# A change to a kernel

A Trainium2 kernel in raw Bass. Each change is traced through the code before it is run; then its result is given, and at the end why.

## The inputs

From the reference program:

~~~python
kernel_name = 'mk_gnn_resnorm_d4_gnn_r32_19a5b2'
~~~

The reference program's inputs, by name, type and shape:

~~~text
x: float32 [50000, 96]
src: int32 [25000]
dst: int32 [25000]
edge_attr_32: float32 [25000, 32]
L0_gnn_W1: float32 [96, 96]
L0_gnn_b1: float32 [96]
L0_gnn_W2: float32 [96, 96]
L0_gnn_b2: float32 [96]
L2_gnn_W1_msg: float32 [96, 96]
L2_gnn_W1_edge: float32 [32, 96]
L2_gnn_W1_root: float32 [96, 96]
L2_gnn_b1: float32 [96]
L2_gnn_W2_msg: float32 [96, 96]
L2_gnn_W2_edge: float32 [32, 96]
L2_gnn_W2_root: float32 [96, 96]
L2_gnn_b2: float32 [96]
L3_gnn_w2: float32 [2, 96, 96]
L3_gnn_b2: float32 [96]
L3_gnn_w3: float32 [3, 96, 96]
L3_gnn_b3: float32 [96]
L3_gnn_w4: float32 [4, 96, 96]
L3_gnn_b4: float32 [96]
L3_gnn_attn_w: float32 [288, 3]
L3_gnn_attn_b: float32 [3]
L3_gnn_fus_w: float32 [288, 96]
L3_gnn_fus_b: float32 [96]
L3_gnn_bn_gamma: float32 [96]
L3_gnn_bn_beta: float32 [96]
~~~

## The kernel

This version passes the check below. Parts that the changes do not touch are left out, as marked.

~~~python
import concourse.bass as bass
from concourse import mybir
from contextlib import ExitStack
F32 = mybir.dt.float32
F16 = mybir.dt.float16
BF16 = mybir.dt.bfloat16
I32 = mybir.dt.int32
U8 = mybir.dt.uint8
ALU = mybir.AluOpType
ACT = mybir.ActivationFunctionType
AX = mybir.AxisListType
N, E, C, DE = 50000, 25000, 96, 32
P = 128
Q = 4
GRP = P * Q
GROUPS = -(-E // GRP)
TILES = -(-N // GRP)
EP, NP = GROUPS * GRP, TILES * GRP
R = 7
# ... lines 20 to 25 stand in the diff
KEEP = 1.0 - ALPHA
EPS = 1e-5
BIG = 3.0e38
FAR = 1 << 17
IDX = GROUPS * Q
def build(nc, t):
    ctx = ExitStack()
    with ctx:
        sb = lambda n, s, d=F32: ctx.enter_context(nc.sbuf_tensor(n, s, d))
        pb = lambda n: ctx.enter_context(nc.psum_tensor(n, [P, 512], F32))
        sem = lambda n: ctx.enter_context(nc.semaphore(n))
        dram = lambda n, s: nc.dram_tensor(n, s, F32, kind="Internal").ap()
        aug = dram("aug", (NP, TW))
        hop_tab = dram("hop_tab", (NP + 2 * EP, C))
        x2_tab = dram("x2_tab", (NP, C))
        c1_tab = dram("c1_tab", (NP, C))
        x3_tab = dram("x3_tab", (NP, C))
        u3_tab = dram("u3_tab", (NP, C))
# ... lines 44 to 50 stand in the diff
        keep = sb("keep", [P, EP], U8)
        src_i = sb("src_i", [P, IDX], I32)
        dst_i = sb("dst_i", [P, IDX], I32)
        put_i = sb("put_i", [P, IDX], I32)
        hop_i = [sb("hopa_i", [P, IDX], I32), sb("hopb_i", [P, IDX], I32)]
        q_i = sb("q_i", [P, IDX], I32)
        sd_in = sb("sd_in", [P, IDX])
        w_hop = sb("w_hop", [P, IDX])
        w_out = sb("w_out", [P, IDX])
# ... lines 60 to 62 left out
        G = sb("G", [P, R, Q * TW])
        sc = sb("sc", [P, 3, GRP])
        eps_col = sb("eps_col", [P, 1])
        tmp = sb("tmp", [P, 2, QC])
# ... lines 67 to 70 left out
        def carve(at, cols, parts=P):
# ... lines 72 to 74 left out
        ps = ctx.enter_context(nc.psum_tensor("ps", [P, 8, 512], F32))
        bank = [ps[:, b, :] for b in range(8)]
        pin, pout, pmm = bank[0:3], bank[3:6], bank[6:8]
# ... lines 78 to 81 left out
        put = [sem(f"put{j}") for j in range(R)]
# ... lines 83 to 87 left out
        scanned = sem("scanned")
        tout = sem("tout")
        done = sem("done")
        freed = sem("freed")
        keeps = sem("keeps")
        pool_turn = sem("pool_turn")
        wr = [sem(f"wr{j}") for j in range(R)]
        ld = [sem(f"ld{j}") for j in range(R)]
        st = [sem(f"st{j}") for j in range(R)]
        def ge(eng, s, v):
            if isinstance(v, int) and v <= 0:
                return
            eng.wait_ge(s, v)
# ... lines 101 to 103 left out
            def step(self, ins):
                ins.then_inc(self.s, 1)
                self.n += 1
                self.eng.wait_ge(self.s, self.at + self.n)
# ... lines 108 to 112 left out
        def loop(eng, n, body, name=None, steps=0, first=True):
            at = chain_at[name] if name else 0
# ... lines 115 to 128 left out
        def barrier(eng, name):
            k = barriers["n"].get(name, 0) + 1
            barriers["n"][name] = k
            eng.drain().then_inc(bar, 1)
            eng.wait_ge(bar, 5 * k)
        S3, GAP3 = [0, 1, 0, 1, 0, 1, 2], [3, 3, 2, 2, 2, 2, 7]
        S2, GAP2 = [0, 1, 0, 1, 0, 1, 0], [1, 3, 2, 2, 2, 2, 2]
        def rows(tab, i, j, base=0, w=None):
            part = tab[bass.ds(i * (R * GRP) + (j * GRP + base), GRP), :]
            if w is not None:
                part = part[:, w[0]:w[1]]
            return part.rearrange("(p q) c -> p q c", p=P)
        def at(i, j, w, n=None, off=0):
            return bass.ds(i * (R * w) + (j * w + off), n or w)
        def v3(ap, w=C):
            return ap.rearrange("p (q c) -> p q c", c=w)
        def spread(ap):
            return ap.unsqueeze(2).to_broadcast([P, Q, C])
        SUM0, DSTS, HOP1, HOP2, HOPL, MAX1, MAX2, CHEB1, CHEB2, CHEB3 = 0, 1, 2, 3, 17, 18, 19, 20, 21, 22
        ROUNDS = (HOPL - HOP2) // 2
        def scans(k):
            return k if isinstance(k, int) and k <= DSTS else k - 1
        SCATTERS = (SUM0, HOPL, MAX1, MAX2, CHEB3)
# ... lines 152 to 156 left out
        def pipeline(eng, n, stages, name=None, steps=0, peel=True):
            top = max(lag for lag, _ in stages)
            base = chain_at[name] if name else 0
            per = steps
# ... lines 161 to 191 left out
        LD, LD_ALL = bases([("keep", 1, GI), ("gin", 2, TI), ("appnp", 2, TI), ("max1", 1, GI), ("conv1", 2, TI),
                            ("max2", 1, GI), ("conv2", 3, TI), ("cheb3", 1, GI), ("attend", 2, TI), ("norm", 2, TI)])
        ST, ST_ALL = bases([("gin", 2, TI), ("appnp", 1, TI), ("conv1", 1, TI), ("conv2", 2, TI), ("attend", 1, TI),
                            ("norm", 1, TI)])
        WR, WR_ALL = bases([("hops", 1, GI * HOPS), ("cheb1", 2, GI), ("cheb2", 2, GI)])
        PUT, PUT_ALL = bases([(k, Q, GI) for k in SCATTERS])
        def ring(start, cols, n=R, parts=P):
            return [carve(start + s * cols, cols, parts) for s in range(n)], start + n * cols
# ... lines 200 to 231 left out
        late0 = o
        d_x, o = ring(o, QC)
        d_z, o = ring(o, QC)
        d_w, o = ring(o, QC)
        d_t, o = ring(o, GRP, 3)
        d_y, o = ring(o, QC)
        d_s, o = ring(o, 4 * Q)
# ... lines 239 to 268 stand in the diff
            "gin": "summed turned copied mixed1 relued mixed2 used centred squared reduced rooted final",
# ... lines 270 to 283 stand in the diff
        block = ctx.enter_context(nc.Block())
        @block.sync
        def _(sp):
            sp.dma_start(src_i[:, :], t["src"].rearrange("(t p q) -> p t q", p=P, q=Q)).then_inc(setup_ld, 16)
            sp.dma_start(dst_i[:, :], t["dst"][1:EP + 1].rearrange("(t p q) -> p t q", p=P, q=Q)).then_inc(setup_ld, 16)
            sp.dma_start(put_i[:, :], t["dst"][2:EP + 2].rearrange("(t p q) -> p t q", p=P, q=Q)).then_inc(setup_ld, 16)
# ... lines 290 to 293 left out
            def load_dst(i, j, ch):
                ge(sp, keeps, cnt(i, j) - R + 1)
                sp.dma_start(keep_ld[j].bitcast(I32)[0:C, :], t["dst"][bass.ds(i * (R * GRP) + j * GRP, GRP + 1)].partition_broadcast(C)).then_inc(ld[j], 16)
# ... lines 297 to 304 left out
            def dense(ph, loads, stores, per=1):
                def load(i, j, ch):
                    ge(sp, dsem[ph, "used"], per * (cnt(i, j) - R + 1))
                    for dst, src, w in loads:
                        sp.dma_start(v3(dst[j], w), rows(src, i, j)).then_inc(ld[j], 16)
                def store(i, j, ch):
                    ge(sp, dsem[ph, "final"], cnt(i, j) + 1)
                    for src, dst, w in stores:
                        sp.dma_start(rows(dst, i, j), v3(src[j], w)).then_inc(st[j], 16)
                pipeline(sp, TI, [(0, load), (R, store)])
                for j in range(R):
                    sp.wait_ge(st[j], ST[ph] + 16 * len(stores) * TI)
                barrier(sp, "sp")
            dense("gin", [(gin_x, t["x"], C), (gin_z, agg_tab, C)], [(gin_o, hop_tab, C), (gin_a, aug, TW)])
            barrier(sp, "sp")
            def hop_store(k, h, parity):
# ... lines 321 to 329 left out
                sp.sem_inc(table_written, 1)
# ... lines 331 to 336 left out
            sp.dma_start(out_sc_[0], sc_keep_dram).then_inc(one["prep_ld"], 16)
            for n in range(2):
                sp.dma_start(w_mix[n][0:C, :], t[f"conv{n}_msg"]).then_inc(one["prep_ld"], 16)
                sp.dma_start(w_mix[n][C:P, :], t[f"conv{n}_edge"]).then_inc(one["prep_ld"], 16)
                sp.dma_start(w_root[n][0:C, :], t[f"conv{n}_root"]).then_inc(one["prep_ld"], 16)
                sp.dma_start(w_root[n][C:C + 1, :], t[f"conv{n}_b"].rearrange("(o c) -> o c", o=1)).then_inc(one["prep_ld"], 16)
            dense("appnp", [(d_x, hop_tab, C), (d_z, agg_tab, C)], [(d_o, x2_tab, C)])
            for n, (k, ph) in enumerate(((MAX1, "max1"), (MAX2, "max2"))):
# ... lines 345 to 351 stand in the diff
                    sp.wait_ge(one["cleared"], 2)
                pipeline(sp, GI, [(0, load_edges)])
                sp.wait_ge(one["zeroed"], 16 * (TILES + 2 + GROUPS))
                barrier(sp, "sp")
                if n == 0:
# ... lines 357 to 362 stand in the diff
                    sp.dma_start(rows(p_slot, i, j, w=(n * C, n * C + C)), v3(cheb_a[j])).then_inc(wr[j], 16)
                    sp.dma_start(rows(q_tab[n], i, j), v3(cheb_b[j])).then_inc(wr[j], 16)
                with sp.Fori(0, GI) as i:
                    for j in range(R):
                        store_cheb(i, j, None)
                for j in range(R):
# ... lines 369 to 386 stand in the diff
        def _(pl):
            ch = straight(pl, "pool")
            ch.step(nc.gpsimd.memset(ident[:, :], 0.0))
            ch.step(nc.gpsimd.affine_select(out=ident[:, :], in_=ident[:, :], compare_op=ALU.not_equal, fill=1.0,
# ... lines 391 to 397 left out
            pl.sem_inc(one["idents"], 1)
            end_straight(ch, "pool")
            def gather(k, table, w):
                def f(i, j, ch=None):
                    pl.wait_ge(staged, k * GROUPS + cnt(i, j) + 1)
                    pl.sem_inc(pool_turn, 1)
                    for q in range(Q):
                        pl.indirect_dma_start(G[:, j, q * w:q * w + w], None, table,
                                              bass.IndirectOffsetOnAxis(ap=get_st[:, j, q:q + 1], axis=0)).then_inc(got[j], 16)
                return f
            def scatter(k, table, w, src):
                def f(i, j, ch=None):
                    if isinstance(k, int) and k == SUM0:
                        pl.wait_ge(one["zeroed"], 16 * TILES)
# ... lines 412 to 418 stand in the diff
                    for q in range(Q):
                        pl.indirect_dma_start(table, bass.IndirectOffsetOnAxis(ap=put_st[:, j, q:q + 1], axis=0),
                                              src[j][:, q * w:q * w + w], None, bounds_check=NP - 1, oob_is_err=False).then_inc(put[j], 16)
                return f
            def scatter_pass(k, table, w, to, tw, src):
                pipeline(pl, GI, [(0, gather(k, table, w)), (R, scatter(k, to, tw, src))])
                for j in range(R):
                    pl.wait_ge(put[j], PUT[k] + 64 * GI)
                barrier(pl, "pool")
# ... lines 428 to 433 left out
            barrier(pl, "pool")
            barrier(pl, "pool")
            gather_pass(DSTS, aug, TW)
            barrier(pl, "pool")
            gather_pass(HOP1, aug, TW)
            barrier(pl, "pool")
# ... lines 440 to 442 left out
            scatter_pass(HOPL, hop_tab, C, agg_tab, C, out_rows)
            barrier(pl, "pool")
            scatter_pass(MAX1, x2_tab, C, agg_tab, C, out_rows)
# ... lines 446 to 463 stand in the diff
                        pe.wait_ge(before, g + 1)
                    ge(pe, got[j], 64 * (k * GI + i + 1))
# ... lines 466 to 484 stand in the diff
                pe.wait_ge(one["hot"], cnt(i, j) + 1)
                for q in range(Q):
                    row = onehot[q].bitcast(F16).rearrange("p (k n) -> p k n", k=2)
                    for k in range(2):
                        first = isinstance(i, int) and i == 0 and j == 0 and q == 0
                        last = nc.tensor.matmul(pmm[k][0:TILES, :], row[:, k, GRP:GRP + TILES], row[:, k, 0:GRP],
                                                start=first, stop=False, skip_group_check=True)
                last.then_inc(one["histed"], 1)
# ... lines 493 to 503 left out
            for n, d in enumerate((6, 7, 8)):
                for q in range(Q):
                    last = nc.tensor.transpose(bank[3 + n][:, q * TILES:(q + 1) * TILES], deg[d][0:TILES, q::Q], ident[0:TILES, 0:TILES])
            last.then_inc(one["step_pe"], 1)
            barrier(pe, "pe")
            def dturn(ph, src, ready, w=C, k=0):
                def f(i, j, ch):
                    if ready is None:
                        pe.wait_ge(ld[j], LD[ph] + 16 * nload[ph] * (i + 1))
                    else:
                        pe.wait_ge(dsem[ph, ready], cnt(i, j) + 1)
                    ge(pe, dsem[ph, "copied"], cnt(i, j) - GAP3[j] + 1)
                    for q in range(Q):
                        last = nc.tensor.transpose(pin[S3[j]][0:C, q * P:(q + 1) * P], src[j][:, q * C:q * C + C], ident[:, :])
                    last.then_inc(dsem[ph, "turned"], 1)
                return f
            def product(ph, lhs, weights, ready):
                def f(i, j, ch):
                    pe.wait_ge(dsem[ph, ready], cnt(i, j) + 1)
                    ge(pe, dsem[ph, "used"], cnt(i, j) - GAP2[j] + 1)
                    for q in range(Q):
                        last = nc.tensor.matmul(pmm[S2[j]][:, q * C:q * C + C], lhs[S3[j]][0:C + 1, q * P:(q + 1) * P], weights[0:C + 1, :],
                                                start=True, stop=True)
                    last.then_inc(dsem[ph, "mixed2"], 1)
# ... lines 528 to 537 left out
            def scan_pass(k, before=None):
                a, b = turn(k, before=before), turn_back(k)
                with pe.Fori(0, GI) as i:
                    for j in range(R):
                        a(i, j)
                        b(i, j)
# ... lines 544 to 551 left out
            pe.wait_ge(one["prep_ld"], 16 * 10)
            for n, (k, ph) in enumerate(((MAX1, "max1"), (MAX2, "max2"))):
                def mix(i, j, ch):
                    g = n * GROUPS + cnt(i, j)
                    pe.wait_ge(moved, GROUPS + g + 1)
                    pe.wait_ge(ld[j], LD[ph] + 16 * (i + 1))
                    ge(pe, scanned, scans(k) * GROUPS + cnt(i, j) - GAP2[j] + 1)
                    nc.tensor.matmul(pmm[S2[j]][0:C, :], w_mix[n], mix_r[S3[j]][:, :], start=True, stop=True).then_inc(mixed, 1)
                pipeline(pe, GI, [(0, turn(k, extra="max")), (0, mix), (0, turn_back(k))])
                barrier(pe, "pe")
# ... lines 562 to 570 stand in the diff
                    rows_out = C + 1 if kk == 0 else C
                    lhs = wh[0][0:C, (filt_at[n] + m) * (C + 1):(filt_at[n] + m) * (C + 1) + rows_out]
                    nc.tensor.matmul(bank[kk][0:rows_out, col:col + C], lhs, fus[0][0:C, n * C:(n + 1) * C],
                                     start=True, stop=True, skip_group_check=True)
            for kk in range(4):
                who = [n for n, (filt, _) in enumerate(FEATS) if kk in filt]
                rows_out = C + 1 if kk == 0 else C
                for x, n in enumerate(who):
                    s0 = (filt_at[n] + kk) * (C + 1)
                    last = nc.tensor.matmul(bank[4 + kk][0:rows_out, 0:3], wh[0][0:C, s0:s0 + rows_out], att[0][0:C, n * 3:n * 3 + 3],
# ... lines 581 to 613 stand in the diff
                last = nc.tensor.matmul(bank[0][:, n * C:(n + 1) * C], bn_wide[n][0:C, :], ident[0:C, 0:C], start=True, stop=True)
            last.then_inc(one["step_pe"], 1)
            barrier(pe, "pe")
            barrier(pe, "pe")
        @block.scalar
        def _(act):
            def stage(k, idx):
                def f(i, j, ch=None):
                    ge(act, taken, k * GROUPS + cnt(i, j) - R + 1)
                    nc.scalar.copy(get_st[:, j, :], idx[:, at(i, j, Q)]).then_inc(staged, 1)
                return f
            def finish(k, evacuate=True):
                def f(i, j, ch=None):
                    ge(act, put[j], PUT[k] + 64 * i)
                    nc.scalar.copy(put_st[:, j, :], put_i[:, at(i, j, Q)]).then_inc(put_ready, 1)
                    if evacuate:
                        act.wait_ge(tout, scans(k) * GROUPS + cnt(i, j) + 1)
                        nc.scalar.copy(out_r[:, j, :], pout[S3[j]][:, 0:QC]).then_inc(freed, 1)
                return f
# ... lines 633 to 649 left out
            def copied(ph, dst):
                def f(i, j, ch):
                    act.wait_ge(dsem[ph, "turned"], cnt(i, j) + 1)
                    ge(act, dsem[ph, "mixed1" if ph == "gin" else "mixed2"], cnt(i, j) - GAP3[j] + 1)
                    nc.scalar.copy(dst[S3[j]][0:C, :], pin[S3[j]][0:C, :]).then_inc(dsem[ph, "copied"], 1)
                return f
            def squares(ph, src, sq):
                def f(i, j, ch):
                    act.wait_ge(dsem[ph, "centred"], cnt(i, j) + 1)
                    ge(act, dsem[ph, "reduced"], cnt(i, j) - GAP3[j] + 1)
                    nc.scalar.activation(sq[S3[j]], src[j], ACT.Square).then_inc(dsem[ph, "squared"], 1)
                return f
            def roots(ph, s):
                def f(i, j, ch):
                    act.wait_ge(dsem[ph, "reduced"], cnt(i, j) + 1)
                    nc.scalar.activation(s[j][:, 3 * Q:4 * Q], s[j][:, 2 * Q:3 * Q], ACT.Sqrt, bias=eps_col[:, :], scale=1.0 / C).then_inc(dsem[ph, "rooted"], 1)
# ... lines 666 to 685 left out
            for n, k in enumerate((MAX1, MAX2)):
                pipeline(act, GI, [(0, stage(k, src_i)), (R, finish(k))])
                barrier(act, "act")
                ph = f"conv{n + 1}"
# ... lines 690 to 712 stand in the diff
            barrier(act, "act")
            pipeline(act, TI, [(0, squares("norm", d_y, d_sq)), (1, roots("norm", d_s))])
            barrier(act, "act")
        @block.vector
        def _(dve):
# ... lines 718 to 741 left out
            def keep_flags(i, j, ch):
                dve.wait_ge(ld[j], LD["keep"] + 16 * (i + 1))
                row = keep_ld[j].bitcast(I32)
                V.tensor_tensor(keep[0:C, at(i, j, GRP)], row[0:C, 1:GRP + 1], row[0:C, 0:GRP], ALU.is_equal).then_inc(keeps, 1)
            def onehots(i, j, ch):
                ge(dve, one["histed"], cnt(i, j))
                for q in range(Q):
                    row = onehot[q].bitcast(F16).rearrange("p (k n) -> p k n", k=2)
                    for n in range(2):
# ... lines 751 to 764 stand in the diff
                    if isinstance(k, int) and k == SUM0:
                        dve.wait_ge(keeps, cnt(i, j) + 1)
                    ge(dve, tout, g - GAP3[j] + 1)
                    ge(dve, scanned, g)
                    V.tensor_tensor_scan(sc[0:C, S3[j], :], m, src, sc[0:C, S3[j - 1], GRP - 1:GRP], *ops).then_inc(scanned, 1)
                return f
# ... lines 771 to 797 left out
            for n in range(3):
                last = V.tensor_copy(node_sc[:, n, :].rearrange("p (t q) -> p q t", q=Q),
# ... lines 800 to 808 left out
                def f(i, j, ch):
                    dve.wait_ge(dsem[ph, "squared"], cnt(i, j) + 1)
                    V.tensor_reduce(s[j][:, 2 * Q:3 * Q], v3(sq[S3[j]]), AX.X, ALU.add).then_inc(dsem[ph, "reduced"], 1)
                return f
            def scaled(ph, y, s, ch, i, j, out, nst):
# ... lines 814 to 849 left out
            def hop(k, h, old, last=False):
                sc_f = scan(k)
# ... lines 852 to 901 left out
                def f(i, j, ch):
                    scaled(ph, d_y, d_s, ch, i, j, d_o, nst).then_inc(dsem[ph, "final"], 1)
# ... lines 904 to 916 left out
            for n, k in enumerate((MAX1, MAX2)):
# ... lines 918 to 925 left out
                def conv_res(i, j, ch):
                    dve.wait_ge(dsem[ph, "mixed2"], cnt(i, j) + 1)
                    dve.wait_ge(ld[j], LD[ph] + 16 * nload[ph] * (i + 1))
                    if n:
# ... lines 930 to 932 left out
                        V.tensor_tensor(a, a, d_w[j], ALU.add).then_inc(dsem[ph, "used"], 1)
                        dve.wait_ge(dsem[ph, "used"], cnt(i, j) + 1)
                        centre(ph, d_y, d_s, ch, j, None)
                    else:
                        V.tensor_tensor(d_y[j], pmm[S2[j]][:, 0:QC], d_z[j], ALU.add).then_inc(dsem[ph, "used"], 1)
                        dve.wait_ge(dsem[ph, "used"], cnt(i, j) + 1)
                        ge(dve, st[j], ST[ph] + 16 * i)
                        V.scalar_tensor_tensor(d_o[j], d_y[j], 0.01, d_y[j], ALU.mult, ALU.max).then_inc(dsem[ph, "final"], 1)
                def conv_out(i, j, ch):
                    ch.step(scaled(ph, d_y, d_s, ch, i, j, d_o, 2))
                    V.tensor_tensor(v3(d_u[j]), v3(d_o[j]), spread(out_sc_[0][:, at(i, j, Q)]), ALU.mult).then_inc(dsem[ph, "final"], 1)
                if n:
                    pipeline(dve, TI, [(1, conv_res), (2, reduce(ph, d_sq, d_s)), (3, conv_out)], "dve", steps=R * 6)
# ... lines 946 to 982 stand in the diff
            V.tensor_scalar(H(0, 1), W(0, 1), -1.0, None, ALU.mult)
            V.tensor_tensor(H(1, 0), W(1, 0), W(1, 2), ALU.subtract)
            V.tensor_scalar(H(1, 1), W(1, 1), -1.0, None, ALU.mult)
# ... lines 986 to 990 left out
            for n in range(3):
                c = filt_at[n] * (C + 1) + C
                last = V.tensor_copy(wh[0][0:C, c:c + 1], wb[0][0:C, n:n + 1])
            ch.step(last)
            dve.sem_inc(one["step_dve"], 1)
            dve.wait_ge(one["step_pe"], 3)
            for kk in range(4):
                kr = C + 1 if kk == 0 else C
                V.tensor_copy(w_feat[kk][0:kr, LOGIT:LOGIT + 3], bank[4 + kk][0:kr, 0:3])
# ... lines 1000 to 1036 stand in the diff
            ch.step(V.bn_stats(stats[0][0:C, (TILES - 1) * 6:TILES * 6], pmm[S2[R - 1]][0:C, :].rearrange("c (q p) -> c q p", q=Q)[:, :, 0:real]))
            end_straight(ch, "dve")
            barrier(dve, "dve")
            ch = straight(dve, "dve")
            b_ = bn[0][0:C, :]
            ch.step(V.bn_aggr(b_[:, 0:2], stats[0][0:C, :]))
            dve.sem_inc(one["step_dve"], 1)
# ... lines 1044 to 1067 left out
def kernel(**inp):
# ... lines 1069 to 1080 left out
    arrays = {
        "x": padded(a["x"], NP, 0),
        "src": padded(a["src"], EP, N),
        "dst": padded(a["dst"], EP + 1, N, front=(-1,)),
        "edge_t": np.ascontiguousarray(padded(a["edge_attr_32"], EP, 0).T),
        "gin_w1": a["L0_gnn_W1"], "gin_b1": a["L0_gnn_b1"], "gin_w2": a["L0_gnn_W2"], "gin_b2": a["L0_gnn_b2"],
# ... lines 1087 to 1095 stand in the diff
        for part, name in (("msg", "_msg"), ("edge", "_edge"), ("root", "_root")):
            arrays[f"conv{n}_{part}"] = a[f"L2_gnn_W{n + 1}{name}"]
        arrays[f"conv{n}_b"] = a[f"L2_gnn_b{n + 1}"]
    arrays = {k: np.ascontiguousarray(v) for k, v in arrays.items()}
# ... lines 1100 to 1108 left out
~~~

## The check

Each version is built for the chip and then run in the instruction-level simulator with its race detector on. The run must end, and the outputs must be finite and agree with the reference within bounds. A version can fail by a data race, a semaphore race, a deadlock, NaN or inf, wrong values, a read of memory that it has not written, or a refusal by the build. The simulator fills memory that was never written with NaN and refuses most reads of bytes that still belong to an earlier tile.

## Change 1, to the kernel above

~~~diff
--- before.py
+++ after.py
@@ -20,6 +20,7 @@
 GI, TI = GROUPS // R, TILES // R
 assert GI * R == GROUPS and TI * R == TILES
 QC = Q * C
+FW = 3 * C + 3
 TW = 100
 HOPS = 16
 ALPHA = 0.1
@@ -44,7 +45,7 @@
         agg_tab = dram("agg_tab", (NP, C))
         q_tab = [dram("q1_tab", (EP + GRP, C)), dram("q2_tab", (EP + GRP, C))]
         p_slot = dram("p_slot", (EP, 2 * C))
-        p_tab = dram("p_tab", (NP, 3 * C))
+        f_tab = dram("f_tab", (NP, FW))
         h_tab = dram("h_tab", (NP, C))
         sc_keep_dram = dram("out_sc_keep", (P, TILES * Q))
         ident = sb("ident", [P, P])
@@ -239,30 +240,33 @@
         d_sq, o = ring(o, QC, 3)
         d_o, o = ring(o, QC)
         d_u, o = ring(o, QC)
-        zeros2, _ = ring(late0, 2 * Q * 3 * C, 1)
+        zeros2, _ = ring(late0, 2 * Q * FW, 1)
         o = late0
-        w_feat, o = ring(o, 291, 4)
+        w_feat, o = ring(o, FW, 4)
+        bn, o = ring(o, 16, 1)
+        late1 = o
         cheb_a, o = ring(o, QC)
         cheb_b, o = ring(o, QC)
-        cheb_p, o = ring(o, 3 * QC)
-        o = late0 + 4 * 291
+        cheb_p, o = ring(o, 3 * QC, 3)
+        cheb_t, o = ring(o, GRP, 6)
+        cheb_f, o = ring(o, Q * FW)
+        o = late1
         a_x, o = ring(o, QC)
-        a_p, o = ring(o, 3 * QC)
-        a_t, o = ring(o, GRP, 12)
+        a_f, o = ring(o, Q * FW)
+        a_t, o = ring(o, GRP, 3)
         a_h, o = ring(o, QC)
         a_s, o = ring(o, 8 * Q)
         stats, o = ring(o, TILES * 6, 1)
-        fus_b, o = ring(o, C, 1)
-        bn, o = ring(o, 16, 1)
-        bn_wide, o = ring(o, P, 2)
+        assert o < late1 + 20000
+        bn_wide, o = ring(late1 + 20000, P, 2)
         bn_row, o = ring(o, 2 * C, 1)
-        o = late0 + 4 * 291
+        o = late1
         wt, o = ring(o, 9 * C, 1)
         wh, o = ring(o, 9 * (C + 1), 1)
         wb, o = ring(o, 3, 1)
         att, o = ring(o, 9, 1)
         fus, o = ring(o, 3 * C, 1)
-        att_b, o = ring(o, 3, 1)
+        att_b, o = ring(o, FW, 1)
         FEATS = [((0, 1), 195), ((0, 1, 2), 99), ((0, 1, 2, 3), 0)]
         LOGIT, WIDE, filt_at = C, [291, 291, 195, 99], [0, 2, 5]
         dsem = {(ph, n): sem(f"{ph}_{n}") for ph, ns in {
@@ -270,14 +274,20 @@
             "appnp": "used centred squared reduced rooted final",
             "conv1": "turned copied mixed2 used final",
             "conv2": "turned copied mixed2 used centred squared reduced rooted final",
-            "attend": "turned copied mixed2 topped raised used turned2 final",
+            "attend": "turned copied mixed2 topped raised summed scaled shared used turned2 final",
             "norm": "used centred squared reduced rooted final"}.items() for n in ns.split()}
         one = {n: sem(n) for n in "idents hot histed cleared puts zeroed step_pe step_dve step_act prep_ld ones_set".split()}
         table_written = sem("table_written")
+        fturned = sem("fturned")
+        fcopied = sem("fcopied")
+        fmixed = sem("fmixed")
+        thirds = sem("thirds")
+        fread = sem("fread")
         outdone = sem("outdone")
         put_ready = sem("put_ready")
         KU = {SUM0: 0, HOPL: 1, MAX1: 2, MAX2: 3, CHEB3: 4}
-        OUTD = {HOPL: 0, CHEB3: GROUPS}
+        OUTD = (HOPL, CHEB3)
+        FBANK, FGAP = [4, 5, 4], [1, 3, 2]
         nload = {"gin": 2, "conv1": 2, "conv2": 3}
         def cnt(i, j):
             return i * R + j
@@ -345,7 +355,7 @@
                 def load_edges(i, j, ch):
                     ge(sp, mixed, n * GROUPS + cnt(i, j) - GAP3[j] + 1)
                     if n == 0:
-                        part = p_tab[bass.ds(i * (2 * R * GRP) + 2 * j * GRP, 2 * GRP), :].rearrange("(p q) c -> p (q c)", p=P)
+                        part = f_tab[bass.ds(i * (2 * R * GRP) + 2 * j * GRP, 2 * GRP), :].rearrange("(p q) c -> p (q c)", p=P)
                         sp.dma_start(part, zeros2[0]).then_inc(one["zeroed"], 16)
                     sp.dma_start(mix_r[S3[j]][C:P, :], t["edge_t"][:, bass.ds(i * (R * GRP) + j * GRP, GRP)]).then_inc(ld[j], 16)
                 if n == 0:
@@ -357,6 +367,13 @@
                     dense("conv1", [(d_x, x2_tab, C), (d_z, agg_tab, C)], [(d_o, c1_tab, C)])
                 else:
                     dense("conv2", [(d_x, c1_tab, C), (d_z, agg_tab, C), (d_w, x2_tab, C)], [(d_o, x3_tab, C), (d_u, u3_tab, C)])
+            for dst, src in ((wt[0][0:C, :], t["cheb_w"]), (wb[0][0:C, :], t["cheb_b"]), (att[0][0:C, :], t["att_w"]),
+                             (att_b[0][C:C + 1, :], t["att_b"].rearrange("(o c) -> o c", o=1)),
+                             (fus[0][0:C, :], t["fus_w"]),
+                             (bn[0][0:C, 4:5], t["bn_g"].rearrange("(c o) -> c o", o=1)),
+                             (bn[0][0:C, 5:6], t["bn_b"].rearrange("(c o) -> c o", o=1))):
+                sp.dma_start(dst, src).then_inc(one["prep_ld"], 16)
+            barrier(sp, "sp")
             for n, ph in enumerate(("cheb1", "cheb2")):
                 def store_cheb(i, j, ch):
                     sp.wait_ge(done, (HOPS - 1 + n) * GROUPS + cnt(i, j) + 1)
@@ -369,18 +386,11 @@
                     sp.wait_ge(wr[j], WR[ph] + 32 * GI)
                 barrier(sp, "sp")
             def load_p(i, j, ch):
-                sp.wait_ge(put[j], PUT[CHEB3] + 64 * i) if not (isinstance(i, int) and i == 0) else None
-                sp.dma_start(v3(cheb_p[j], 3 * C)[:, :, 0:2 * C], rows(p_slot, i, j)).then_inc(ld[j], 16)
+                ge(sp, fturned, 3 * (cnt(i, j) - GAP3[j] + 1))
+                sp.dma_start(v3(cheb_p[S3[j]], 3 * C)[:, :, 0:2 * C], rows(p_slot, i, j)).then_inc(ld[j], 16)
             pipeline(sp, GI, [(0, load_p)])
             barrier(sp, "sp")
-            for dst, src in ((wt[0][0:C, :], t["cheb_w"]), (wb[0][0:C, :], t["cheb_b"]), (att[0][0:C, :], t["att_w"]),
-                             (att_b[0][C:C + 1, :], t["att_b"].rearrange("(o c) -> o c", o=1)),
-                             (fus[0][0:C, :], t["fus_w"]), (fus_b[0][:, :], t["fus_b"].partition_broadcast(P)),
-                             (bn[0][0:C, 4:5], t["bn_g"].rearrange("(c o) -> c o", o=1)),
-                             (bn[0][0:C, 5:6], t["bn_b"].rearrange("(c o) -> c o", o=1))):
-                sp.dma_start(dst, src).then_inc(one["prep_ld"], 16)
-            barrier(sp, "sp")
-            dense("attend", [(a_x, x3_tab, C), (a_p, p_tab, 3 * C)], [(a_h, h_tab, C)], per=4)
+            dense("attend", [(a_x, x3_tab, C), (a_f, f_tab, FW)], [(a_h, h_tab, C)])
             barrier(sp, "sp")
             dense("norm", [(d_x, x3_tab, C), (d_z, h_tab, C)], [(d_o, t["out"], C)])
         @block.gpsimd
@@ -412,7 +422,7 @@
                     pl.wait_ge(put_ready, KU[k] * GROUPS + cnt(i, j) + 1)
                     pl.sem_inc(pool_turn, 1)
                     if k in OUTD:
-                        pl.wait_ge(outdone, OUTD[k] + cnt(i, j) + 1)
+                        pl.wait_ge(*((outdone, cnt(i, j) + 1) if k == HOPL else (fread, 4 * cnt(i, j) + 4)))
                     else:
                         pl.wait_ge(freed, scans(k) * GROUPS + cnt(i, j) + 1)
                     pl.sem_inc(pool_turn, 1)
@@ -446,18 +456,19 @@
             barrier(pl, "pool")
             scatter_pass(MAX2, c1_tab, C, agg_tab, C, out_rows)
             barrier(pl, "pool")
+            barrier(pl, "pool")
             gather_pass(CHEB1, u3_tab, C)
             barrier(pl, "pool")
             gather_pass(CHEB2, q_tab[0], C)
             barrier(pl, "pool")
-            scatter_pass(CHEB3, q_tab[1], C, p_tab, 3 * C, cheb_p)
-            barrier(pl, "pool")
+            scatter_pass(CHEB3, q_tab[1], C, f_tab, FW, cheb_f)
             barrier(pl, "pool")
             barrier(pl, "pool")
             barrier(pl, "pool")
         @block.tensor
         def _(pe):
-            def turn(k, extra=None, before=None):
+            def turn(k, extra=None, before=None, ring_=(pin, S3, GAP3)):
+                banks, S, GAP = ring_
                 def f(i, j, ch=None):
                     g = cnt(i, j)
                     if before is not None:
@@ -466,19 +477,20 @@
                     if extra == "max":
                         ge(pe, moved, (k - MAX1 + 1) * GROUPS + g - GAP3[j] + 1)
                     else:
-                        ge(pe, scanned, scans(k) * GROUPS + g - GAP3[j] + 1)
+                        ge(pe, scanned, scans(k) * GROUPS + g - GAP[j] + 1)
                     w = TW if before is not None else C
                     for q in range(Q):
-                        last = nc.tensor.transpose(pin[S3[j]][0:C, q::Q], G[:, j, q * w:q * w + C], ident[:, :])
+                        last = nc.tensor.transpose(banks[S[j]][0:C, q::Q], G[:, j, q * w:q * w + C], ident[:, :])
                     last.then_inc(taken, 1)
                 return f
-            def turn_back(k):
+            def turn_back(k, ring_=(pout, S3, GAP3)):
+                banks, S, GAP = ring_
                 def f(i, j, ch=None):
                     g = scans(k) * GROUPS + cnt(i, j)
                     pe.wait_ge(scanned, g + 1)
-                    ge(pe, freed, g - GAP3[j] + 1)
+                    ge(pe, freed, g - GAP[j] + 1)
                     for q in range(Q):
-                        last = nc.tensor.transpose(pout[S3[j]][:, q * C:q * C + C], sc[0:C, S3[j], q::Q], ident[0:C, 0:C])
+                        last = nc.tensor.transpose(banks[S[j]][:, q * C:q * C + C], sc[0:C, S3[j], q::Q], ident[0:C, 0:C])
                     last.then_inc(tout, 1)
                 return f
             def hist(i, j, ch):
@@ -562,9 +574,6 @@
                 ph = f"conv{n + 1}"
                 pipeline(pe, TI, [(0, dturn(ph, d_x, None)), (1, product(ph, d_t, w_root[n], "copied"))])
                 barrier(pe, "pe")
-            for k in (CHEB1, CHEB2, CHEB3):
-                scan_pass(k)
-                barrier(pe, "pe")
             pe.wait_ge(one["step_dve"], 4)
             for n, (filt, col) in enumerate(FEATS):
                 for m, kk in enumerate(filt):
@@ -581,33 +590,54 @@
                                             start=(x == 0), stop=(x == len(who) - 1))
             last.then_inc(one["step_pe"], 1)
             barrier(pe, "pe")
-            def a_turn(kk):
-                def f(i, j, ch):
-                    if kk == 0:
-                        pe.wait_ge(ld[j], LD["attend"] + 32 * (i + 1))
-                    ge(pe, dsem["attend", "copied"], 4 * cnt(i, j) + kk - 1)
+            for k in (CHEB1, CHEB2):
+                scan_pass(k)
+                barrier(pe, "pe")
+            def f_turn(i, j, ch):
+                for n in range(3):
+                    x = 3 * cnt(i, j) + n
+                    if n == 2:
+                        pe.wait_ge(thirds, cnt(i, j) + 1)
+                    elif n == 0:
+                        pe.wait_ge(ld[j], LD["cheb3"] + 16 * (i + 1))
+                    ge(pe, fcopied, x - FGAP[n] + 1)
                     for q in range(Q):
-                        s_ = a_x[j][:, q * C:q * C + C] if kk == 0 else a_p[j][:, q * 3 * C + (kk - 1) * C:q * 3 * C + kk * C]
-                        last = nc.tensor.transpose(bank[kk % 2][0:C, q * P:(q + 1) * P], s_, ident[:, :])
-                    last.then_inc(dsem["attend", "turned"], 1)
-                return f
+                        at_ = q * 3 * C + n * C
+                        last = nc.tensor.transpose(bank[FBANK[n]][0:C, q * P:(q + 1) * P],
+                                                   cheb_p[S3[j]][:, at_:at_ + C], ident[:, :])
+                    last.then_inc(fturned, 1)
+            def f_mix(i, j, ch):
+                pe.wait_ge(fcopied, 3 * cnt(i, j) + 3)
+                for q in range(Q):
+                    ge(pe, fread, 4 * cnt(i, j) + q - 1)
+                    for n in range(3):
+                        last = nc.tensor.matmul(bank[6 + q % 2][:, 0:WIDE[n + 1]], cheb_t[S2[j] * 3 + n][0:C, q * P:(q + 1) * P],
+                                                w_feat[n + 1][0:C, 0:WIDE[n + 1]], start=(n == 0), stop=(n == 2), skip_group_check=True)
+                    last.then_inc(fmixed, 1)
+            pipeline(pe, GI, [(0, turn(CHEB3, ring_=(bank[0:2], S2, GAP2))), (0, turn_back(CHEB3, ring_=(bank[2:4], S2, GAP2))),
+                              (1, f_turn), (1, f_mix)])
+            barrier(pe, "pe")
+            def a_turn(i, j, ch):
+                pe.wait_ge(ld[j], LD["attend"] + 32 * (i + 1))
+                ge(pe, dsem["attend", "copied"], cnt(i, j) - GAP2[j] + 1)
+                for q in range(Q):
+                    last = nc.tensor.transpose(bank[S2[j]][0:C, q * P:(q + 1) * P], a_x[j][:, q * C:q * C + C], ident[:, :])
+                last.then_inc(dsem["attend", "turned"], 1)
             def a_mix(i, j, ch):
                 pe.wait_ge(one["ones_set"], 3)
-                pe.wait_ge(dsem["attend", "copied"], 4 * cnt(i, j) + 4)
+                pe.wait_ge(dsem["attend", "copied"], cnt(i, j) + 1)
+                ge(pe, dsem["attend", "summed"], cnt(i, j))
                 for q in range(Q):
-                    ge(pe, dsem["attend", "used"], 4 * cnt(i, j) + q - 3)
-                    for kk in range(4):
-                        kr = C + 1 if kk == 0 else C
-                        last = nc.tensor.matmul(bank[2 + q][:, 0:WIDE[kk]], a_t[S3[j] * 4 + kk][0:kr, q * P:(q + 1) * P], w_feat[kk][0:kr, 0:WIDE[kk]],
-                                                start=(kk == 0), stop=(kk == 3), skip_group_check=True)
-                    last.then_inc(dsem["attend", "mixed2"], 1)
+                    last = nc.tensor.matmul(bank[2 + q][:, 0:FW], a_t[S3[j]][0:C + 1, q * P:(q + 1) * P], w_feat[0][0:C + 1, :],
+                                            start=True, stop=True)
+                last.then_inc(dsem["attend", "mixed2"], 1)
             def a_back(i, j, ch):
-                pe.wait_ge(dsem["attend", "used"], 4 * cnt(i, j) + 4)
+                pe.wait_ge(dsem["attend", "used"], cnt(i, j) + 1)
                 ge(pe, dsem["attend", "final"], cnt(i, j) - GAP2[j] + 1)
                 for q in range(Q):
                     last = nc.tensor.transpose(pmm[S2[j]][0:C, q * P:(q + 1) * P], a_h[j][:, q * C:q * C + C], ident[:, :])
                 last.then_inc(dsem["attend", "turned2"], 1)
-            pipeline(pe, TI, [(0, a_turn(0)), (0, a_turn(1)), (0, a_turn(2)), (0, a_turn(3)), (0, a_mix), (1, a_back)])
+            pipeline(pe, TI, [(0, a_turn), (1, a_mix), (2, a_back)])
             barrier(pe, "pe")
             pe.wait_ge(one["step_dve"], 6)
             for n in range(2):
@@ -690,23 +720,33 @@
                 tail = [(2, squares(ph, d_y, d_sq)), (3, roots(ph, d_s))] if n else []
                 pipeline(act, TI, [(0, copied(ph, d_t))] + tail)
                 barrier(act, "act")
+            barrier(act, "act")
             stage_pass(CHEB1, src_i)
             barrier(act, "act")
             stage_pass(CHEB2, q_i)
             barrier(act, "act")
-            pipeline(act, GI, [(0, stage(CHEB3, q_i)), (R, finish(CHEB3, evacuate=False))])
-            barrier(act, "act")
-            barrier(act, "act")
-            def a_copied(kk):
-                def f(i, j, ch):
-                    act.wait_ge(dsem["attend", "turned"], 4 * cnt(i, j) + kk + 1)
-                    ge(act, dsem["attend", "mixed2"], 4 * (cnt(i, j) - GAP3[j] + 1))
-                    nc.scalar.copy(a_t[S3[j] * 4 + kk][0:C, :], bank[kk % 2][0:C, :]).then_inc(dsem["attend", "copied"], 1)
-                return f
+            def f_copied(i, j, ch):
+                for n in range(3):
+                    act.wait_ge(fturned, 3 * cnt(i, j) + n + 1)
+                    ge(act, fmixed, 4 * (cnt(i, j) - GAP2[j] + 1))
+                    nc.scalar.copy(cheb_t[S2[j] * 3 + n][0:C, :], bank[FBANK[n]][0:C, :]).then_inc(fcopied, 1)
+            pipeline(act, GI, [(0, stage(CHEB3, q_i)), (R, finish(CHEB3, evacuate=False)), (R - 1, f_copied)])
+            barrier(act, "act")
+            def a_copied(i, j, ch):
+                act.wait_ge(dsem["attend", "turned"], cnt(i, j) + 1)
+                ge(act, dsem["attend", "mixed2"], cnt(i, j) - GAP3[j] + 1)
+                nc.scalar.copy(a_t[S3[j]][0:C, :], bank[S2[j]][0:C, :]).then_inc(dsem["attend", "copied"], 1)
+            def a_scaled(i, j, ch):
+                act.wait_ge(dsem["attend", "scaled"], cnt(i, j) + 1)
+                ge(act, st[j], ST["attend"] + 16 * i)
+                for q in range(Q):
+                    e = a_s[j][:, Q + 3 * q + 2:Q + 3 * q + 3]
+                    ins = nc.scalar.activation(a_h[j][:, q * C:q * C + C], a_f[j][:, q * FW:q * FW + C], ACT.Copy, scale=e)
+                ins.then_inc(dsem["attend", "shared"], 1)
             def a_exp(i, j, ch):
                 act.wait_ge(dsem["attend", "topped"], cnt(i, j) + 1)
                 nc.scalar.activation(a_s[j][:, Q:4 * Q], a_s[j][:, Q:4 * Q], ACT.Exp).then_inc(dsem["attend", "raised"], 1)
-            pipeline(act, TI, [(0, a_copied(kk)) for kk in range(4)] + [(1, a_exp)])
+            pipeline(act, TI, [(0, a_copied), (1, a_exp), (1, a_scaled)])
             barrier(act, "act")
             act.wait_ge(one["step_dve"], 5)
             nc.scalar.activation(bn[0][0:C, 2:3], bn[0][0:C, 1:2], ACT.Sqrt, bias=eps_col[0:C, :]).then_inc(one["step_act"], 1)
@@ -751,14 +791,12 @@
                         V.tensor_scalar(row[:, n, 0:GRP], iota_lo[0].bitcast(F16), lo_hi[:, 2 * n, at(i, j, Q, 1, q)], None, ALU.is_equal)
                         last = V.tensor_scalar(row[:, n, GRP:GRP + P], iota_hi[0].bitcast(F16), lo_hi[:, 2 * n + 1, at(i, j, Q, 1, q)], None, ALU.is_equal)
                 last.then_inc(one["hot"], 1)
-            def scan(k, data=None, mask=None, op=None):
-                data = data or [b[0:C, :] for b in pin]
-                slot = S3
+            def scan(k, mask=None, banks=pin, S=S3):
                 def f(i, j, ch=None):
                     g = scans(k) * GROUPS + cnt(i, j)
                     if mask is None:
                         dve.wait_ge(taken, k * GROUPS + cnt(i, j) + 1)
-                        src, m, ops = pin[S3[j]][0:C, :], keep[0:C, at(i, j, GRP)], (ALU.mult, ALU.add)
+                        src, m, ops = banks[S[j]][0:C, :], keep[0:C, at(i, j, GRP)], (ALU.mult, ALU.add)
                     else:
                         dve.wait_ge(mixed, (k - MAX1) * GROUPS + cnt(i, j) + 1)
                         src, m, ops = pmm[S2[j]][0:C, :], mask[0:C, at(i, j, GRP)], (ALU.add, ALU.max)
@@ -946,37 +984,8 @@
                 else:
                     pipeline(dve, TI, [(1, conv_res)])
                 barrier(dve, "dve")
-            for n, k in enumerate((CHEB1, CHEB2)):
-                sc_f = scan(k)
-                def cheb(i, j, ch):
-                    g = scans(k) * GROUPS + cnt(i, j)
-                    sc_f(i, j)
-                    dve.wait_ge(tout, g + 1)
-                    ge(dve, wr[j], WR["cheb1" if n == 0 else "cheb2"] + 32 * i)
-                    w = spread(w_out[:, at(i, j, Q)])
-                    V.tensor_tensor(v3(cheb_a[j]), v3(pout[S3[j]][:, 0:QC]), w, ALU.mult).then_inc(freed, 1)
-                    dve.wait_ge(freed, g + 1)
-                    V.tensor_tensor(v3(cheb_b[j]), v3(cheb_a[j]), w, ALU.mult).then_inc(done, 1)
-                with dve.Fori(0, GI) as i:
-                    for j in range(R):
-                        cheb(i, j, None)
-                barrier(dve, "dve")
-            sc_l = scan(CHEB3)
-            def cheb_last(i, j, ch):
-                g = scans(CHEB3) * GROUPS + cnt(i, j)
-                sc_l(i, j)
-                dve.wait_ge(tout, g + 1)
-                a, b = tmp[:, j % 2, :], v3(cheb_p[j], 3 * C)
-                V.tensor_tensor(v3(a), v3(pout[S3[j]][:, 0:QC]), spread(w_out[:, at(i, j, Q)]), ALU.mult).then_inc(freed, 1)
-                dve.wait_ge(freed, g + 1)
-                dve.wait_ge(ld[j], LD["cheb3"] + 16 * (i + 1))
-                V.scalar_tensor_tensor(b[:, :, 2 * C:3 * C], v3(a), -2.0, b[:, :, 0:C], ALU.mult, ALU.add).then_inc(outdone, 1)
-            with dve.Fori(0, GI) as i:
-                for j in range(R):
-                    cheb_last(i, j, None)
-            barrier(dve, "dve")
             ch = straight(dve, "dve")
-            dve.wait_ge(one["prep_ld"], 16 * 18)
+            dve.wait_ge(one["prep_ld"], 16 * 17)
             W = lambda n, m: wt[0][0:C, (filt_at[n] + m) * C:(filt_at[n] + m + 1) * C]
             H = lambda n, m: wh[0][0:C, (filt_at[n] + m) * (C + 1):(filt_at[n] + m) * (C + 1) + C]
             V.tensor_copy(H(0, 0), W(0, 0))
@@ -1000,37 +1009,73 @@
                 V.tensor_copy(w_feat[kk][0:kr, 0:C], bank[kk][0:kr, 0:C])
                 if WIDE[kk] > C + 3:
                     ch.step(V.tensor_copy(w_feat[kk][0:kr, C + 3:WIDE[kk]], bank[kk][0:kr, C + 3:WIDE[kk]]))
-            ch.step(V.tensor_tensor(w_feat[0][C:C + 1, LOGIT:LOGIT + 3], w_feat[0][C:C + 1, LOGIT:LOGIT + 3], att_b[0][C:C + 1, :], ALU.add))
+            ch.step(V.tensor_tensor(w_feat[0][C:C + 1, :], w_feat[0][C:C + 1, :], att_b[0][C:C + 1, :], ALU.add))
             end_straight(ch, "dve")
             barrier(dve, "dve")
+            for n, k in enumerate((CHEB1, CHEB2)):
+                sc_f = scan(k)
+                def cheb(i, j, ch):
+                    g = scans(k) * GROUPS + cnt(i, j)
+                    sc_f(i, j)
+                    dve.wait_ge(tout, g + 1)
+                    ge(dve, wr[j], WR["cheb1" if n == 0 else "cheb2"] + 32 * i)
+                    w = spread(w_out[:, at(i, j, Q)])
+                    V.tensor_tensor(v3(cheb_a[j]), v3(pout[S3[j]][:, 0:QC]), w, ALU.mult).then_inc(freed, 1)
+                    dve.wait_ge(freed, g + 1)
+                    V.tensor_tensor(v3(cheb_b[j]), v3(cheb_a[j]), w, ALU.mult).then_inc(done, 1)
+                with dve.Fori(0, GI) as i:
+                    for j in range(R):
+                        cheb(i, j, None)
+                barrier(dve, "dve")
+            def cheb_last(i, j, ch):
+                g = scans(CHEB3) * GROUPS + cnt(i, j)
+                dve.wait_ge(tout, g + 1)
+                a, b = tmp[:, j % 2, :], v3(cheb_p[S3[j]], 3 * C)
+                V.tensor_tensor(v3(a), v3(bank[2 + S2[j]][:, 0:QC]), spread(w_out[:, at(i, j, Q)]), ALU.mult).then_inc(freed, 1)
+                dve.wait_ge(freed, g + 1)
+                dve.wait_ge(ld[j], LD["cheb3"] + 16 * (i + 1))
+                V.scalar_tensor_tensor(b[:, :, 2 * C:3 * C], v3(a), -2.0, b[:, :, 0:C], ALU.mult, ALU.add).then_inc(thirds, 1)
+            def f_rows(i, j, ch):
+                dve.wait_ge(put_ready, KU[CHEB3] * GROUPS + cnt(i, j) + 1)
+                for q in range(Q):
+                    dve.wait_ge(fmixed, 4 * cnt(i, j) + q + 1)
+                    V.tensor_copy(cheb_f[j][:, q * FW:(q + 1) * FW], bank[6 + q % 2][:, 0:FW]).then_inc(fread, 1)
+            pipeline(dve, GI, [(0, scan(CHEB3, banks=bank[0:2], S=S2)), (0, cheb_last), (2, f_rows)])
+            barrier(dve, "dve")
             for s_ in range(3):
-                V.memset(a_t[s_ * 4][C:C + 1, :], 1.0).then_inc(one["ones_set"], 1)
+                V.memset(a_t[s_][C:C + 1, :], 1.0).then_inc(one["ones_set"], 1)
             wide = ps[:, 2:2 + Q, :]
-            def a_soft(i, j, ch):
-                dve.wait_ge(dsem["attend", "mixed2"], 4 * cnt(i, j) + 4)
-                s_ = a_s[j]
-                logit = wide[:, :, LOGIT:LOGIT + 3]
+            def a_sum(i, j, ch):
+                dve.wait_ge(dsem["attend", "mixed2"], cnt(i, j) + 1)
+                s_, f_ = a_s[j], v3(a_f[j], FW)
+                logit = f_[:, :, LOGIT:LOGIT + 3]
                 e3 = s_[:, Q:4 * Q].rearrange("p (q k) -> p q k", k=3)
+                V.tensor_tensor(f_, wide[:, :, 0:FW], f_, ALU.add).then_inc(dsem["attend", "summed"], 1)
+                dve.wait_ge(dsem["attend", "summed"], cnt(i, j) + 1)
                 ch.step(V.tensor_reduce(s_[:, 0:Q], logit, AX.X, ALU.max))
                 V.tensor_tensor(e3, logit, s_[:, 0:Q].unsqueeze(2).to_broadcast([P, Q, 3]), ALU.subtract).then_inc(dsem["attend", "topped"], 1)
+            def a_soft(i, j, ch):
+                s_ = a_s[j]
+                e3 = s_[:, Q:4 * Q].rearrange("p (q k) -> p q k", k=3)
                 dve.wait_ge(dsem["attend", "raised"], cnt(i, j) + 1)
                 ch.step(V.tensor_reduce(s_[:, 4 * Q:5 * Q], e3, AX.X, ALU.add))
                 ch.step(V.reciprocal(s_[:, 4 * Q:5 * Q], s_[:, 4 * Q:5 * Q]))
-                ch.step(V.tensor_tensor(e3, e3, s_[:, 4 * Q:5 * Q].unsqueeze(2).to_broadcast([P, Q, 3]), ALU.mult))
-                ge(dve, st[j], ST["attend"] + 16 * i)
-                for n in (2, 1, 0):
+                V.tensor_tensor(e3, e3, s_[:, 4 * Q:5 * Q].unsqueeze(2).to_broadcast([P, Q, 3]), ALU.mult).then_inc(dsem["attend", "scaled"], 1)
+            def a_fuse(i, j, ch):
+                dve.wait_ge(dsem["attend", "shared"], cnt(i, j) + 1)
+                f_ = v3(a_f[j], FW)
+                for n in (1, 0):
                     col = FEATS[n][1]
                     for q in range(Q):
-                        h = a_h[j][:, q * C:q * C + C]
-                        ins = V.scalar_tensor_tensor(h, wide[:, q, col:col + C], e3[:, q, n:n + 1], fus_b[0][:, :] if n == 2 else h, ALU.mult, ALU.add)
-                        if n == 0:
-                            ins.then_inc(dsem["attend", "used"], 1)
-                        elif q == Q - 1:
-                            ch.step(ins)
+                        h, e = a_h[j][:, q * C:q * C + C], a_s[j][:, Q + 3 * q + n:Q + 3 * q + n + 1]
+                        ins = V.scalar_tensor_tensor(h, f_[:, q, col:col + C], e, h, ALU.mult, ALU.add)
+                    if n:
+                        ch.step(ins)
+                ins.then_inc(dsem["attend", "used"], 1)
             def a_stats(i, j, ch):
                 dve.wait_ge(dsem["attend", "turned2"], cnt(i, j) + 1)
                 V.bn_stats(stats[0][0:C, at(i, j, 6)], pmm[S2[j]][0:C, :]).then_inc(dsem["attend", "final"], 1)
-            pipeline(dve, TI, [(0, a_soft), (1, a_stats)], "dve", steps=R * 6)
+            pipeline(dve, TI, [(1, a_sum), (2, a_soft), (3, a_fuse), (4, a_stats)], "dve", steps=R * 4)
             ch = straight(dve, "dve")
             real = (N - (TILES - 1) * GRP) // Q
             dve.wait_ge(dsem["attend", "final"], TILES)
@@ -1087,9 +1132,9 @@
         "cheb_w": np.concatenate([w.T for n in (2, 3, 4) for w in a[f"L3_gnn_w{n}"]], axis=1),
         "cheb_b": np.stack([a[f"L3_gnn_b{n}"] for n in (2, 3, 4)], axis=1),
         "att_w": a["L3_gnn_attn_w"].reshape(3, C, 3).transpose(1, 0, 2).reshape(C, 9),
-        "att_b": a["L3_gnn_attn_b"],
+        "att_b": np.concatenate([a["L3_gnn_fus_b"], a["L3_gnn_attn_b"], a["L3_gnn_fus_b"], a["L3_gnn_fus_b"]]),
         "fus_w": a["L3_gnn_fus_w"].reshape(3, C, C).transpose(1, 0, 2).reshape(C, 3 * C),
-        "fus_b": a["L3_gnn_fus_b"], "bn_g": a["L3_gnn_bn_gamma"], "bn_b": a["L3_gnn_bn_beta"],
+        "bn_g": a["L3_gnn_bn_gamma"], "bn_b": a["L3_gnn_bn_beta"],
     }
     arrays["dst"][-1] = N + 1
     for n in range(2):
~~~

### Trace

1. Hunks in order.
- Constants: `FW = 3*C+3` = 291; `p_tab` [NP, 288] becomes `f_tab` [NP, 291].
- SBUF rings: `zeros2` grows, `bn` moved behind `w_feat`; `cheb_p` 3 slots; new `cheb_t` (6), `cheb_f` (7), `a_f`; `bn_wide`/`bn_row` at late1+20000; `att_b` widened.
- Semaphores: `fturned`, `fcopied`, `fmixed`, `thirds`, `fread`; attend gains `summed scaled shared`; `OUTD` becomes a tuple; `FBANK`, `FGAP` added.
- SP: weight loads move ahead of cheb1; `load_p` is gated on `fturned`; attend loads `f_tab`.
- Pool: CHEB3 scatters `cheb_f` and waits on `fread`; one barrier moves.
- PE: `turn`/`turn_back` take a bank ring; scans move after weight preparation; new `f_turn`, `f_mix`; attend is rewritten.
- ACT: `f_copied`, `a_copied`, `a_scaled`, new lags.
- DVE: `scan` signature, CHEB3 pipeline, attend split in four stages with lags 1 to 4.
- Host: `att_b` becomes a concatenation, `fus_b` goes.

2. Numbers: GROUPS = 49, TILES = 98, GI = 7, TI = 14. `att_b` is 96+3+96+96 = 291 = FW. Each fused block now carries the fusion bias, and the softmax weights sum to 1, so the bias still enters once. The `f_tab` zero fill covers 1024 rows, 8 per partition, 8*291 = 2328 = `2 * Q * FW`. Shapes agree.

3. Do the new rings outgrow the old? Old end: 1164+2688+8064+6144+2688+224+588+96+16+256+192 = 22120 words past late0. New cheb end: 1180+2688+2688+3456+3072+8148 = 21232; bn end: 1180+20000+256+192 = 21628. Neither is larger. The attend rings take 2688+8148+1536+2688+224+588 = 15872, under the assert. The d_ rings end at late0+18928, below `bn_row`, which therefore stays clear of the norm phase.

4. Barriers after conv2. SP: prep, cheb1, cheb2, cheb3, attend, the extra one, norm = 7. Pool: one added, two between gathers, one in `scatter_pass`, three = 7. PE, ACT and DVE also give 7. `prep_ld`: ten before, seven loads now, so `16 * 17` is exact.

5. Does moving the loads earlier strike live data? They follow conv2's closing barrier, and `zeros2` drained before the max1 barrier. `cheb_a` reuses the `wt` area only after the prep barrier. This closes.

6. CHEB3 bank reuse. `FBANK` 4,5,4 with `FGAP` 1,3,2: for x = 3, bank 4 was last used at x = 2, and the wait is `fcopied` >= 3. For x = 4, bank 5 was last used at x = 1, wait >= 2. Both are right. `f_mix` alternates banks 6 and 7: item 4c+q waits `fread` >= 4c+q-1, so the item two back has been copied out. `S2`/`GAP2` fit banks 0-1 and 2-3. No bank is overwritten early.

7. Can those waits all be met? In PE's list `[(0, turn), (0, turn_back), (1, f_turn), (1, f_mix)]`, step s holds turn(s), turn_back(s), f_turn(s-1), f_mix(s-1). In DVE's `[(0, scan), (0, cheb_last), (2, f_rows)]`, step s holds scan(s), cheb_last(s), f_rows(s-2). The pipeline's body is left out, so both uniform orders inside a step are tried.

8. List order, first tiles. PE step 0: turn(0), turn_back(0). Step 1: turn(1), turn_back(1), f_turn(0), then f_mix(0). There q=0 waits -1 and q=1 waits 0, both skipped; q=2 waits `fread` >= 1. That comes only from f_rows(0), `V.tensor_copy(cheb_f[j]...).then_inc(fread, 1)`. DVE runs scans 0 and 1, then step 2 begins with scan(2), which has `dve.wait_ge(taken, k * GROUPS + cnt(i, j) + 1)`, turn(2)'s increment. turn(2) is PE step 2, behind the blocked f_mix(0). So f_mix(0) waits for f_rows(0), f_rows(0) for scan(2), scan(2) for turn(2), and turn(2) for f_mix(0): a closed cycle.

9. Does deepest-lag-first order open it? PE step 1 then has f_mix(0) ahead of turn(1). DVE runs scan(1) in step 1, before f_rows(0) in step 2. scan(1) needs turn(1), behind f_mix(0), which again lacks `fread` >= 1. It is closed as well. Only an order differing between the engines would escape: PE in list order with DVE deepest first.

10. Could another engine supply the missing count? `fread` has one printed producer, f_rows. That stage also waits on `put_ready`, from ACT finish(0) at step 7, after f_copied(0) at step 6. stage(7) needs only turn(0) and finish(0) needs `put` at its base, so ACT can reach them. ACT is not the block; the PE-DVE cycle is.

11. Attend, same question. PE `[(0, a_turn), (1, a_mix), (2, a_back)]`; DVE `[(1, a_sum), (2, a_soft), (3, a_fuse), (4, a_stats)]`. In list order, PE step 2 ends with a_back(0), which waits `used` >= 1 from a_fuse(0). DVE step 3 runs a_sum(2) first, needing `mixed2` >= 3 from a_mix(2), PE step 3, behind a_back(0). Deepest first: a_back(0) precedes a_mix(1), a_sum(1) precedes a_fuse(0), and a_sum(1) needs a_mix(1). A second cycle appears under either uniform order.

12. Remaining checks. The chain takes 1+2+1 steps per tile, so `R * 4` agrees. `load_p` waits for the third transpose of the tile that last held its slot, and `cheb_last` waits for that load, so `cheb_p` is safe. GpSimd touches no PSUM, since it scatters from SBUF `cheb_f`. `a_scaled` reads `a_f` after `scaled`, and `a_fuse` follows `shared`. The call sites of `scan` for max are left out.

13. Weighing. Cheb1, cheb2 and preparation show no fault, so the first fault met is in CHEB3's opening tiles. It does not depend on timing: with one order of stages on both engines, PE blocks at f_mix(0), q=2, and DVE at a scan. The attend cycle would follow. The doubt is the unprinted body of `pipeline`. The forecast is a hang.

Verdict before the run: it deadlocks (chance of passing: 14 in 100).

### Result

The version deadlocked.

~~~text
DeadlockException: Deadlock detected!
simulate(): machine quiescent with 29 timeline(s) still parked — deadlock:
  Core 0: PE waits for DVE, DVE waits for PE.
  The program has branches, so an instruction said to be still to come may never run.
  Core 0: PE is stuck at I-8295 (Matmult, kernel.py:614): fread (Sem216) is 0 and must be >= 1. DVE I-16798 (TensorCopy, kernel.py:1042) would add 1, but comes 6 instructions after I-16789, where DVE is stuck; 55 more instructions would add to it.
  Core 0: DVE is stuck at I-16789 (EventSemaphore, just before kernel.py:807): taken (Sem121) is 1080 and must be >= 1081. PE I-8307 (Matmult, kernel.py:483) would add 1, but comes 10 instructions after I-8295, where PE is stuck; 11 more instructions would add to it.
  Core 0: SP is stuck at I-2018 (DMACopy, kernel.py:390): fturned (Sem212) is 3 and must be >= 6. PE I-8319 (Matmult
~~~

## Trying a fix

Step 8 found it, in list order: PE's `fread` >= 1 is f_mix(0), q=2, and DVE's `taken` >= 1081 = 22*49+2+1 is scan(2), ahead of f_rows(0). SP's `fturned` line, cut short, follows from PE. The lags need correcting, including a_back's, whose cycle is in step 11.

~~~diff
--- before.py
+++ after.py
@@ -638,5 +638,5 @@
                     last = nc.tensor.transpose(pmm[S2[j]][0:C, q * P:(q + 1) * P], a_h[j][:, q * C:q * C + C], ident[:, :])
                 last.then_inc(dsem["attend", "turned2"], 1)
-            pipeline(pe, TI, [(0, a_turn), (1, a_mix), (2, a_back)])
+            pipeline(pe, TI, [(0, a_turn), (1, a_mix), (3, a_back)])
             barrier(pe, "pe")
             pe.wait_ge(one["step_dve"], 6)
@@ -1041,5 +1041,5 @@
                     dve.wait_ge(fmixed, 4 * cnt(i, j) + q + 1)
                     V.tensor_copy(cheb_f[j][:, q * FW:(q + 1) * FW], bank[6 + q % 2][:, 0:FW]).then_inc(fread, 1)
-            pipeline(dve, GI, [(0, scan(CHEB3, banks=bank[0:2], S=S2)), (0, cheb_last), (2, f_rows)])
+            pipeline(dve, GI, [(0, scan(CHEB3, banks=bank[0:2], S=S2)), (0, cheb_last), (1, f_rows)])
             barrier(dve, "dve")
             for s_ in range(3):
~~~

With lag 1, f_rows(c) precedes scan(c+2) and drains f_mix(c) while PE is in it; ACT's finish(c) needs only older scatters. With lag 3, a_mix(c+2) precedes a_back(c), so a_sum(c+2) and a_fuse(c) can run. Buffers, banks and counts stay as they were, each still guarded by its semaphore. The risk is a race or chain miscount in phases that the hang hid, resting on the unprinted `pipeline`; passing is more likely than not. Chance of passing: 77 in 100.

The patched version stopped with an error in the simulator.

~~~text
ValueError: sem-ge-reg wait on semaphore #214 (fmixed) compares with register Activation_tmp_11377 = -4, which the hardware reads as unsigned 4294967292. A wait value must be between 0 and 2147483647.
~~~

### A second try, on top of the first

The deadlock message is gone, and a fault that it hid shows. The attend cure is probably untested. The message names `fmixed` and an Activation register holding -4. ACT's only `fmixed` wait is in f_copied: `4 * (cnt(i, j) - GAP2[j] + 1)`. For tile 1, GAP2[1] = 3 gives 4*(1-3+1) = -4. `ge` skips only Python integers. At lag R - 1 tile 1 runs at step 7, where `pipeline` likely has a register for `i`, while tile 0's value is a skipped integer. Change 1 set this off with the new stage. Lag R - 2 would put f_copied(1) before finish(0), whose `put_ready` f_rows(0) needs, and deadlock. The repair can supply a never-negative count that still guards `cheb_t`. No other printed lagged stage goes negative.

~~~diff
--- before.py
+++ after.py
@@ -729,5 +729,5 @@
                 for n in range(3):
                     act.wait_ge(fturned, 3 * cnt(i, j) + n + 1)
-                    ge(act, fmixed, 4 * (cnt(i, j) - GAP2[j] + 1))
+                    ge(act, fmixed, 4 * cnt(i, j))
                     nc.scalar.copy(cheb_t[S2[j] * 3 + n][0:C, :], bank[FBANK[n]][0:C, :]).then_inc(fcopied, 1)
             pipeline(act, GI, [(0, stage(CHEB3, q_i)), (R, finish(CHEB3, evacuate=False)), (R - 1, f_copied)])
~~~

The count 4c is never negative, and asks for f_mix(c-1), at least as late as the slot's last reader. It adds no cycle: PE issues f_mix(c-1) before f_turn(c), whose `fturned` ACT already awaits. f_mix(c) waits for `fcopied` 3c+3, so its increments follow this wait. What remains is a fault later on, in attend or the normalisation, which no run has shown to be reached; passing stays more likely than not. Chance of passing: 80 in 100.

The patched version passed the check.

The pass confirms the three edits together; the attend lag had no run of its own, and the patched version was not run on a chip. The patch cures both faults. The wait `4 * cnt(i, j)` is stricter than the slot needs except at j = 0, but adds no order in effect, since the `fturned` wait before it already follows f_mix(c-1) on PE. No part of the change is given up. The second try's guess at the register form of `i` fits the pass; `pipeline` stays unprinted. Its sentence that no other printed lagged stage goes negative holds only for register counts: f_turn(0) at n=1, f_mix(0) at q=0 and a_back(1) each work out to -1, but they run in the first steps, where the count is evidently still a Python integer that `ge` skips.

## Why change 1 failed

The rule comes from the code and the first message: a consumer's stage must precede, on its own engine, any wait that can be met only behind the blocked producer. Before the change, CHEB3 used `scan_pass` and `cheb_last`, both at lag 0, with no f_mix on PE to wait for a later stage of DVE. In attend, `used` came from a_soft at lag 0 and a_back ran at lag 1.

The second rule comes from `ge` and the second message: `ge` drops a count of zero or less only when it is a Python integer, so a register count must be non-negative for every tile that the loop can reach. No stage at lag R - 1 with a gap wait stood in the printed lines before f_copied.

A chip would hang on the first fault too: the Trainium skill's PSUM page states that VectorE's queue is strict FIFO and that matmuls start in program order, and its hang guide lists unsatisfiable semaphore waits as a cause.

The trace in hindsight. The forecast of a hang was right, and step 8 decided it. The recounted totals 22120, 21232, 21628, 15872 and 18928 and the seven barriers hold.

Steps 7 to 9 rested on the left-out body of `pipeline`. The first result settles it for these tiles: the list order of step 8 applies.

Step 11's attend cycle was not reached in the failing version. Under list order it closes as the step says. The patched version does not have it: `(3, a_back)` puts a_mix(2) ahead of a_back(0).

The trace checked the gaps of `FBANK` and of the bank rings, but did not work out f_copied's `fmixed` count for the first tiles at its lag. That second fault showed only once the deadlock was gone.

To carry over. When the software pipelines of two engines wait on each other, for a free buffer or for data, write out the first steps of both stage lists. For each wait, check that the stage that raises its count comes, on its engine, before any wait that the waiting engine can meet only after the blocked one. Then work out each gap wait for the first tiles that a stage's lag carries into the loop, where a count below zero is no longer skipped.
